# A change to a kernel

A Trainium2 kernel in raw Bass. Each change is traced through the code before it is run; then its result is given, and at the end why.

## The inputs

From the reference program:

~~~python
kernel_name = 'mk_adj_resnorm_d2_adj_256_8a5bd3'
~~~

The reference program's inputs, by name, type and shape:

~~~text
x: float32 [8, 2048, 256]
adj: int32 [2048, 2048]
L0_gnn_Wq: float32 [256, 256]
L0_gnn_bq: float32 [256]
L0_gnn_Wk: float32 [256, 256]
L0_gnn_bk: float32 [256]
L0_gnn_Wv: float32 [256, 256]
L0_gnn_bv: float32 [256]
L0_gnn_Wo: float32 [256, 256]
L0_gnn_bo: float32 [256]
L0_gnn_gamma: float32 [256]
L0_gnn_beta: float32 [256]
L1_gnn_W: float32 [256, 256]
L1_gnn_a: float32 [512, 1]
~~~

## The kernel

This version passes the check below. Parts that the changes do not touch are left out, as marked.

~~~python
from contextlib import ExitStack
import concourse.bass as bass
from concourse import mybir
ALU = mybir.AluOpType
ACT = mybir.ActivationFunctionType
F32 = mybir.dt.float32
BF16 = mybir.dt.bfloat16
I32 = mybir.dt.int32
I8 = mybir.dt.int8
P = 128
HEADS = 4
CLIP = 10.0
EPS = 1e-5
# ... lines 14 to 18 left out
def layer0(nc, x, xT, adjT, wqT, wkT, wvT, woT, bq, bk, bv, bo, gamma, beta, x1):
    B, N, F = x.shape
    KB = F // P
    DH = F // HEADS
    PAIRS = HEADS // 2
    JB = N // P
    NC = N // CW
    T = CW // P
    STEPS = NC * JB
    HALF = P // 2
    QUAD = P // HEADS
    HALVES = DH // QUAD
    LIM = CLIP * DH ** 0.5
    SJ = SEG // P
    SEGS = STEPS // SJ
    CSEGS = JB // SJ
    CTX_LAG, DEN_LAG, NORM_LAG = 3, 3, 5
    VU = JB // 2
    assert SJ == 2 and NC == 4 and JB == 16 and B >= 2 and HALVES == 2 and T == 4
# ... lines 38 to 42 left out
    NEXT = {48: ("q", 0, 0), 49: ("q", 0, 1), 52: ("k", 0, 0), 57: ("k", 0, 1), 58: ("k", 1, 0), 59: ("k", 1, 1),
            60: ("v", 0), 61: ("v", 1), 62: ("v", 2), 63: ("v", 3)}
    assert not set(uses) & set(NEXT)
    order = sorted([*uses, *NEXT])
    PRJ = len(order)
    FIRST = len(NEXT)
    LAST = B * PRJ
    def count(b, per, n=0):
        i, s = b
        return i * per + (s * per + n)
# ... lines 53 to 56 left out
    def back(b, n, per):
        return (b, n) if n >= 0 else ((b[0], b[1] - 1), n + per)
    def use_number(b, n, more):
        skipped = 0 if more else sum(other < n for other in NEXT)
        return count(b, PRJ, FIRST + order.index(n) - skipped)
    def use_at(b, n, more):
        if n in uses:
            return b, uses[n]
        return (following(b), NEXT[n]) if more and n in NEXT else None
# ... lines 66 to 75 left out
    with ExitStack() as ctx:
        def sb(name, shape, dt=F32):
            return ctx.enter_context(nc.sbuf_tensor(name, shape, dt))
        def sem(name):
            return ctx.enter_context(nc.semaphore(name))
        clip_hi = sb("clip_hi", [P, JB, N], I8)
        x_cols = sb("x_cols", [P, KB, N])
        k_cols = sb("k_cols", [P, PAIRS, N])
        v_rows = sb("v_rows", [P, JB, F])
        q_cols = sb("q_cols", [P, 2, PAIRS, CW])
        probs = sb("probs", [P, RING, HEADS, CW])
        psums = sb("psums", [P, 2, HEADS, CW])
        inv_den = sb("inv_den", [P, 2, CW])
        seg_ctx = sb("seg_ctx", [P, 2, HALVES, CW])
        ctx_t = sb("ctx_t", [P, 2, HALVES, CW])
        x_rows = sb("x_rows", [P, 2, T, F])
        res = sb("res", [P, 2, T, F])
        wq = sb("wq", [P, KB, F])
        wk = sb("wk", [P, KB, F])
        wv = sb("wv", [P, KB, F])
# ... lines 96 to 102 stand in the diff
        ones = sb("ones", [P, QUAD])
        bn = sb("bn", [P, 2, T, 6])
        mv = sb("mv", [P, 2, T, 2])
        var_eps = sb("var_eps", [P, 2, T])
        tick = sb("tick", [P, 1])
        minus_half = sb("minus_half", [P, T])
        rstd = sb("rstd", [P, 2, T])
        nmr = sb("nmr", [P, 2, T])
        sc_ps = ctx.enter_context(nc.psum_tensor("sc_ps", [P, PAIRS, 2, CW], F32))
        ctx_ps = ctx.enter_context(nc.psum_tensor("ctx_ps", [P, HALVES, CW], F32))
# ... lines 113 to 118 stand in the diff
        s_xT = sem("x_cols_loaded")
        s_x = [sem("x_rows_loaded0"), sem("x_rows_loaded1")]
        s_xfree = sem("x_rows_used")
        s_fill = sem("slot_filled")
        s_read = sem("slot_read")
        s_k = sem("k_ready")
        s_v = sem("v_ready")
        s_prj = sem("prj_filled")
        s_prjfree = sem("prj_read")
        s_q = sem("q_ready")
        s_exp = sem("probs_ready")
        s_pv = sem("context_added")
        s_pool = sem("segment_summed")
        s_den = sem("den_ready")
        s_ln = sem("den_logged")
        s_inv = sem("den_inverted")
# ... lines 135 to 139 left out
        s_ag = [sem("mean_var_1"), sem("mean_var_2")]
        s_ve = [sem("var_eps_1"), sem("var_eps_2")]
        s_pw = [sem("rstd_1"), sem("rstd_2")]
        s_rs = [sem("nmr_1"), sem("nmr_2")]
        s_n = [sem("normed_1"), sem("normed_2")]
        s_gam = sem("times_gamma")
# ... lines 146 to 149 left out
        def quad(h):
            return slice(QUAD * h, QUAD * h + QUAD)
# ... lines 152 to 155 left out
        def _(sp):
            for w, d in ((wk, wkT), (wv, wvT), (wq, wqT), (wo, woT)):
                sp.dma_start(w[:, :, :], d.rearrange("(k p) o -> p k o", p=P)).then_inc(s_w, 16)
# ... lines 159 to 171 left out
                             res[:, c % 2, :, :]).then_inc(s_x1[c % 2], 16)
            def chunk(b, c, prev, more):
                if prev == 2:
                    store_x1(*back(b, c - 2, NC))
                load_rows(b, c)
                if c == 2 and more:
                    sp.wait_ge(s_prj, use_number(b, LAST_Q, more) + 1)
                    sp.dma_start(x_cols[:, :, :], batch_of(xT, following(b))
                                 .rearrange("(k p) n -> p k n", p=P)).then_inc(s_xT, 16)
            def tail(b):
                store_x1(b, NC - 2)
                store_x1(b, NC - 1)
                for s in s_x1:
                    sp.wait_ge(s, 16 + 16 * B * NC // 2)
            run(sp, lambda: None, chunk, tail)
        @block.gpsimd
        def _(pool):
            pool.memset(ones[:, :], 1.0).then_inc(s_ones, 1)
# ... lines 190 to 200 stand in the diff
                    pair = slice(2 * p, 2 * p + 2)
                    pool.wait_ge(s_exp, count(b, PAIRS * STEPS, PAIRS * (SJ * q + 1) + p + 1))
                    pool.tensor_tensor(psums[:, q % 2, pair, :], probs[:, (SJ * q) % RING, pair, :],
                                       probs[:, (SJ * q + 1) % RING, pair, :], ALU.add).then_inc(s_pool, 1)
            def add_segment(b, q):
                c, k = divmod(q, CSEGS)
                pool.wait_ge(s_norm, count(b, SEGS, 2 + q + 1))
                pool.wait_ge(s_acc, count(b, SEGS, 2 + q))
                if k == 0:
                    pool.sem_inc(s_acc, 1)
                    return
                pool.tensor_tensor(ctx_t[:, c % 2, :, :], ctx_t[:, c % 2, :, :], seg_ctx[:, q % 2, :, :],
                                   ALU.add).then_inc(s_acc, 1)
            def chunk(b, c, prev, more):
                for k in range(CSEGS):
                    q = c * CSEGS + k
                    if prev or q >= 2:
                        add_segment(*back(b, q - 2, SEGS))
# ... lines 219 to 225 stand in the diff
                for q in range(SEGS - 2, SEGS):
                    add_segment(b, q)
                inverse_deviation(b, NC - 1, 0)
                inverse_deviation(b, NC - 1, 1)
# ... lines 230 to 240 stand in the diff
                act.activation(k_cols[:, p, c * CW:(c + 1) * CW], prj_ps[:, :], ACT.Identity,
                               bias=bk_c[:, p:p + 1]).then_inc(s_k, 1)
                act.wait_ge(s_k, count(b, PAIRS * NC, PAIRS * c + p + 1))
                act.sem_inc(s_prjfree, 1)
            def take_q(b, c, p):
                act.activation(q_cols[:, c % 2, p, :], prj_ps[:, :], ACT.Identity,
# ... lines 247 to 263 stand in the diff
                               scale=rstd[:, which, t:t + 1], bias=nmr[:, which, t:t + 1])\
                   .then_inc(s_n[which], 1)
            def invert(b, q):
                act.wait_ge(s_den, count(b, SEGS, 2 + q + 1))
                act.wait_ge(s_norm, count(b, SEGS, q + 1))
                act.activation(inv_den[:, q % 2, :], den_ps[:, :], ACT.Ln).then_inc(s_ln, 1)
                act.wait_ge(s_ln, count(b, SEGS, 1 + q + 1))
                act.activation(inv_den[:, q % 2, :], inv_den[:, q % 2, :], ACT.Exp, scale=-1.0)\
                   .then_inc(s_inv, 1)
            def prologue():
                for u, n in enumerate(NEXT):
                    take((0, 0), NEXT[n], u)
            def chunk(b, c, prev, more):
                for j in range(JB):
                    n = c * JB + j
                    for p in range(PAIRS):
                        pair = slice(2 * p, 2 * p + 2)
                        act.wait_ge(s_read, count(b, PAIRS * STEPS, 2 + PAIRS * n + p + 1))
                        act.activation(probs[:, n % RING, pair, :], probs[:, n % RING, pair, :], ACT.Exp,
                                       scale=DH ** -0.5).then_inc(s_exp, 1)
                        at = PAIRS * j + p
                        if prev and at in (23, 24, 25, 26):
                            norm(*back(b, c - 1, NC), at - 23, 0)
                        if prev == 2 and at in (9, 10, 11, 12):
                            norm(*back(b, c - 2, NC), at - 9, 1)
                    used = use_at(b, n, more)
                    if used:
                        take(*used, use_number(b, n, more))
                    if n % SJ == 1 and (prev or n >= DEN_LAG):
                        at, m = back(b, n - DEN_LAG, STEPS)
                        invert(at, m // SJ)
            def tail(b):
# ... lines 296 to 298 left out
                for which in range(2):
                    for t in range(T):
                        norm(b, NC - 1, t, which)
            run(act, prologue, chunk, tail)
        @block.tensor
        def _(pe):
            pe.sem_inc(s_pv, RING)
            pe.sem_inc(s_den, 2)
            pe.sem_inc(s_ln, 1)
            pe.wait_ge(s_w, 160)
            pe.wait_ge(s_ones, 1)
            def project(b, use, number):
                kind, *which = use
                pe.wait_ge(s_prjfree, number + 1)
                if kind == "k":
                    c, p = which
                    for k in range(KB):
                        last = pe.matmul(prj_ps[:, :], wk[:, k, p * P:(p + 1) * P],
                                         x_cols[:, k, c * CW:(c + 1) * CW], start=(k == 0), stop=(k == KB - 1))
                if kind == "q":
                    c, p = which
                    for k in range(KB):
                        last = pe.matmul(prj_ps[:, :], wq[:, k, p * P:(p + 1) * P],
                                         x_cols[:, k, c * CW:(c + 1) * CW], start=(k == 0), stop=(k == KB - 1))
                if kind == "v":
                    g, = which
                    for t in range(2):
                        for k in range(KB):
                            last = pe.matmul(prj_ps[:, t * F:(t + 1) * F],
                                             x_cols[:, k, (2 * g + t) * P:(2 * g + t + 1) * P], wv[:, k, :],
                                             start=(k == 0), stop=(k == KB - 1))
                if kind == "o":
                    (at, c), t = b, which[0]
                    if t == 0:
                        pe.wait_ge(s_acc, count(at, SEGS, 2 + CSEGS * (c + 1)))
                    for z in range(HALVES):
                        last = pe.matmul(prj_ps[:, 0:F], ctx_t[:, c % 2, z, t * P:(t + 1) * P], wo[:, z, :],
                                         start=(z == 0), stop=(z == HALVES - 1))
                last.then_inc(s_prj, 1)
            def scores(b, n):
                c, j = divmod(n, JB)
                if j == 0:
                    pe.wait_ge(s_q, count(b, PAIRS * NC, PAIRS * (c + 1)))
                if c == 0 and j % T == 0:
                    pe.wait_ge(s_k, count(b, PAIRS * NC, PAIRS * (j // T + 1)))
                for p in range(PAIRS):
                    pe.wait_ge(s_read, count(b, PAIRS * STEPS, PAIRS * n + p + 1))
                    for hh in range(2):
                        rows = head_rows(hh)
                        last = pe.matmul(sc_ps[:, p, hh, :], k_cols[rows, p, j * P:(j + 1) * P],
                                         q_cols[rows, c % 2, p, :], start=True, stop=True)
                    last.then_inc(s_fill, 1)
            def context(b, n):
                c, j = divmod(n, JB)
                q = n // SJ
                if c == 0 and j % 2 == 0:
                    pe.wait_ge(s_v, count(b, VU, j // 2 + 1))
                if n % SJ == 0:
                    pe.wait_ge(s_norm, count(b, SEGS, q + 2))
                pe.wait_ge(s_exp, count(b, PAIRS * STEPS, PAIRS * (n + 1)))
                for z in range(HALVES):
                    for h in range(HEADS):
                        at = h * DH + z * QUAD
                        last = pe.matmul(ctx_ps[quad(h), z, :], v_rows[:, j, at:at + QUAD],
                                         probs[:, n % RING, h, :], start=(n % SJ == 0), stop=(n % SJ == SJ - 1))
                last.then_inc(s_pv, 1)
            def denominator(b, q):
                pe.wait_ge(s_pool, count(b, PAIRS * SEGS, RING + PAIRS * (q + 1)))
                pe.wait_ge(s_ln, count(b, SEGS, q + 1))
                for h in range(HEADS):
# ... lines 369 to 377 stand in the diff
                    scores(b, n)
                    used = use_at(b, n, more)
                    if used:
                        of, use = used
                        if n == min(NEXT):
                            pe.wait_ge(s_xT, count(b, 16, 32))
                        if use[0] != "o":
                            project(of, use, use_number(b, n, more))
                        elif prev:
                            project(back(b, c - 1, NC), use, use_number(b, n, more))
                        elif use[1] == 0:
                            pe.wait_ge(s_prjfree, use_number(b, n, more) + 1)
                            pe.sem_inc(s_prj, T)
                    if n % SJ == 1 and (prev or n >= DEN_LAG):
                        at, m = back(b, n - DEN_LAG, STEPS)
                        denominator(at, m // SJ)
                    if prev or n >= CTX_LAG:
                        context(*back(b, n - CTX_LAG, STEPS))
            def tail(b):
                context(b, STEPS - 3)
                denominator(b, SEGS - 1)
                context(b, STEPS - 2)
                context(b, STEPS - 1)
                for t in range(T):
                    project((b, NC - 1), ("o", t), LAST + t)
            run(pe, prologue, chunk, tail)
        @block.vector
        def _(dve):
            dve.sem_inc(s_read, 2)
            dve.sem_inc(s_prjfree, 1)
            dve.sem_inc(s_norm, 2)
# ... lines 409 to 421 stand in the diff
                dve.wait_ge(s_pv, count(b, STEPS, RING + SJ * (q + 1)))
                if k == 0:
                    to = ctx_t[:, c % 2, :, :]
                else:
                    dve.wait_ge(s_acc, count(b, SEGS, q + 1))
                    to = seg_ctx[:, q % 2, :, :]
                dve.tensor_tensor(to, ctx_ps[:, :, :], inv_den[:, q % 2, :][:, None, :].broadcast_to([P, HALVES, CW]),
                                  ALU.mult).then_inc(s_norm, 1)
            def add_bo(b, c, half):
                two = slice(2 * half, 2 * half + 2)
                if half == 0:
                    dve.wait_ge(s_x[c % 2], count(b, 16 * (NC // 2), 16 * (c // 2 + 1)))
                    dve.wait_ge(s_x1[c % 2], count(b, 16 * (NC // 2), 16 * (c // 2 + 1)))
                dve.tensor_tensor(res[:, c % 2, two, :], x_rows[:, c % 2, two, :],
                                  bo_r[:, None, :].broadcast_to([P, 2, F]), ALU.add).then_inc(s_xb, 1)
            def add_beta(b, c, half):
                two = slice(2 * half, 2 * half + 2)
                dve.wait_ge(s_xb, count(b, 2 * NC, 2 * c + 2))
                dve.tensor_tensor(x_rows[:, c % 2, two, :], x_rows[:, c % 2, two, :],
                                  beta_r[:, None, :].broadcast_to([P, 2, F]), ALU.add).then_inc(s_xbeta, 1)
            def add_projection(b, c, t, number):
                dve.wait_ge(s_prj, number + 1)
                dve.wait_ge(s_xb, count(b, 2 * NC, 2 * c + 2))
                dve.tensor_tensor(res[:, c % 2, t, :], prj_ps[:, 0:F], res[:, c % 2, t, :], ALU.add)\
                   .then_inc(s_prjfree, 1)
                dve.wait_ge(s_prjfree, 1 + number + 1)
                dve.bn_stats(bn[:, 0, t, :], res[:, c % 2, t, :]).then_inc(s_bn[0], 1)
            def stats(b, c, t):
                dve.wait_ge(s_z, count(b, 2 * NC, 2 * c + 1 + t // 2))
# ... lines 451 to 467 stand in the diff
                dve.tensor_tensor(res[:, c % 2, two, :], res[:, c % 2, two, :],
                                  gamma_r[:, None, :].broadcast_to([P, 2, F]), ALU.mult).then_inc(s_gam, 1)
            def add_x(b, c, half):
                two = slice(2 * half, 2 * half + 2)
                dve.wait_ge(s_gam, count(b, 2 * NC, 2 * c + 1 + half))
                dve.wait_ge(s_xbeta, count(b, 2 * NC, 2 * c + 1 + half))
                dve.tensor_tensor(res[:, c % 2, two, :], res[:, c % 2, two, :],
                                  x_rows[:, c % 2, two, :], ALU.add).then_inc(s_z, 1)
                if half == 1:
                    dve.wait_ge(s_z, count(b, 2 * NC, 2 * c + 2))
                    dve.sem_inc(s_xfree, 1)
            def clip_piece(i):
                c, q = divmod(i, 4)
                dve.wait_ge(s_adj[i % 4], 16 * (i // 4 + 1))
                piece = stage[:, i % 4, :]
                dve.tensor_scalar(piece, piece, 0, int(2 * LIM), ALU.not_equal, ALU.mult).then_inc(s_flag, 1)
                dve.wait_ge(s_flag, 2 * i + 1)
                dve.tensor_scalar(clip_hi[:, 4 * q:4 * q + 4, c * CW:(c + 1) * CW],
                                  piece.rearrange("p (a i) -> p a i", a=4), -LIM, None, ALU.add)\
# ... lines 487 to 497 stand in the diff
                c, j = divmod(n, JB)
                pair = slice(2 * p, 2 * p + 2)
                dve.wait_ge(s_fill, count(b, PAIRS * STEPS, PAIRS * n + p + 1))
                if p == 0:
                    dve.wait_ge(s_pv, count(b, STEPS, n + 1))
                if n % SJ == 0:
                    dve.wait_ge(s_pool, count(b, PAIRS * SEGS, n + p + 1))
                dve.scalar_tensor_tensor(
                    out=probs[:, n % RING, pair, :], in0=sc_ps[:, p, :, :], scalar=-LIM,
                    in1=clip_hi[:, j, c * CW:(c + 1) * CW][:, None, :].broadcast_to([P, 2, CW]),
                    op0=ALU.max, op1=ALU.min).then_inc(s_read, 1)
            def chunk(b, c, prev, more):
                before = back(b, c - 1, NC)
                for j in range(JB):
                    n = c * JB + j
                    if n % SJ == 1 and (prev or n >= NORM_LAG):
                        at, m = back(b, n - NORM_LAG, STEPS)
# ... lines 515 to 546 stand in the diff
                            dve.wait_ge(s_prj, use_number(b, n, more) + 1)
# ... lines 548 to 556 stand in the diff
                    normalise(b, q)
# ... lines 558 to 564 stand in the diff
                    add_x(b, c, half)
# ... lines 566 to 572 stand in the diff
    KB = F // P
    JB = N // P
    NC = N // CW
    T = CW // P
    STEPS = NC * JB
    ERING = 8
    AHEAD = 3
    OUT_BANKS = 6
    TU, WU, SU = KB * NC, JB, NC
    USES = TU + WU + SU
    uses_at = [1 + u for u in range(TU)] + [10 + 27 * j // JB for j in range(JB)] \
        + [37 + 2 * c for c in range(NC)]
    TAKEN = 4
    assert len(uses_at) == USES and uses_at[-1] + TAKEN < STEPS - AHEAD
    def uses_in(n):
        return [u for u, at in enumerate(uses_at) if at == n]
    assert NC * T == JB and B % 2 == 0 and B >= 4
# ... lines 590 to 595 left out
    def count(b, per, n=0):
        i, s = b
        return i * (2 * per) + (s * per + n)
# ... lines 599 to 617 left out
    with ExitStack() as ctx:
        def sb(name, shape, dt=F32):
            return ctx.enter_context(nc.sbuf_tensor(name, shape, dt))
        def sem(name):
            return ctx.enter_context(nc.semaphore(name))
# ... lines 623 to 643 left out
        mv = sb("mv1", [P, T, 2])
        var_eps = sb("var_eps1", [P, T])
# ... lines 646 to 649 left out
        rstd = sb("rstd1", [P, T])
        nmr = sb("nmr1", [P, T])
# ... lines 652 to 655 left out
        prep_ps = ctx.enter_context(nc.psum_tensor("prep_ps", [P, 2, CW], F32))
        out_ps = ctx.enter_context(nc.psum_tensor("out_ps", [P, OUT_BANKS, CW], F32))
        s_w = sem("b_weights_loaded")
# ... lines 659 to 685 left out
        s_ag = sem("b_mean_var")
        s_ve = sem("b_var_eps")
        s_pw = sem("b_rstd")
        s_rs = sem("b_nmr")
# ... lines 690 to 694 left out
        def _(sp):
            sp.dma_start(w_ext[:, :, 1:F + 1], W.rearrange("(k p) o -> p k o", p=P)).then_inc(s_w, 16)
            for r, i in ((a1_r, 0), (a2_r, 1)):
                sp.dma_start(r[:, :], a.rearrange("(s o) one -> s (o one)", s=2)[i].partition_broadcast(P))\
                  .then_inc(s_w, 16)
# ... lines 700 to 720 left out
            def steps(b, chunks, prev, more):
                for c in chunks:
                    if c == 1 and more and not (isinstance(b[0], int) and 2 * b[0] + b[1] + 2 >= B):
                        sp.wait_ge(s_prep, count(following(b), USES, TU))
                        load_x((b[0], b[1] + 2))
                    if not prev:
                        continue
                    before = chunk_before(b, c)
                    store_chunk(*before)
                    if more or c + 1 < NC:
                        sp.wait_ge(s_r, count(before[0], NC, before[1] + 1))
# ... lines 732 to 738 left out
        def _(pool):
# ... lines 740 to 746 left out
            def reduce(b):
                p = b[1] % 2
                pool.wait_ge(s_best, count(b, JB, JB))
                pool.tensor_tensor(pool_tick[:, :], minus_half[:, 0:1], minus_half[:, 1:2], ALU.add)
                pool.partition_all_reduce(low[:, p, :], best[:, p, :], P, bass.bass_isa.ReduceOp.max)\
                    .then_inc(s_all, 1)
            def add_mask(b, c, j):
# ... lines 754 to 756 left out
                pool.tensor_tensor(tile, tile, mask[:, j, c * CW:(c + 1) * CW], ALU.add).then_inc(s_logp, 1)
            def less_one(b, c):
                pool.wait_ge(s_xr[c % 2], count(b, 16 * (NC // 2), 16 * (c // 2 + 1)))
                pool.tensor_tensor(x_res[:, c % 2, :, :], x_res[:, c % 2, :, :],
                                   one[:, :, None].broadcast_to([P, T, F]), ALU.subtract).then_inc(s_x1r, 1)
            def residual(b, c):
                pool.wait_ge(s_elu, count(b, NC, c + 1))
                pool.wait_ge(s_x1r, count(b, NC, c + 1))
                pool.tensor_tensor(h[:, c % 2, :, :], h[:, c % 2, :, :], x_res[:, c % 2, :, :], ALU.add)\
                    .then_inc(s_r, 1)
            def inverse_deviation(b, c):
                pool.wait_ge(s_ve, count(b, NC, c + 1))
                pool.tensor_tensor(rstd[:, :], var_eps[:, :], minus_half[:, :], ALU.pow).then_inc(s_pw, 1)
# ... lines 770 to 777 left out
            def steps(b, chunks, prev, more):
                for c in chunks:
                    if c == NC - 1 and more:
                        reduce(following(b))
                    if prev:
                        less_one(*chunk_before(b, c))
                    for j in ON_POOL:
                        if j == 13 and prev:
                            inverse_deviation(*chunk_before(b, c))
                        add_mask(b, c, j)
                        if j == 5 and prev:
# ... lines 789 to 798 left out
        def _(act):
            act.sem_inc(s_prepread, 2)
            act.preload_act_table_set("exp_and_others")
            act.wait_ge(s_w, 48)
            def take(b, u):
# ... lines 804 to 815 left out
                act.activation(dst, src, ACT.Copy).then_inc(s_prepread, 1)
# ... lines 817 to 836 left out
            def norm_h(b, c, t):
                if t == 0:
                    act.wait_ge(s_rs, count(b, NC, c + 1))
                act.activation(h[:, c % 2, t, :], h[:, c % 2, t, :], ACT.Identity,
                               scale=rstd[:, t:t + 1], bias=nmr[:, t:t + 1]).then_inc(s_y, 1)
# ... lines 842 to 846 left out
            def steps(b, chunks, prev, more):
                for c in chunks:
                    before = chunk_before(b, c)
                    for j in range(JB):
# ... lines 851 to 853 left out
                        elif more:
# ... lines 855 to 861 left out
                        for u in uses_in(n - TAKEN) if more else ():
                            take(following(b), u)
                        if prev and j == 2:
                            scale_h(*before)
                        if prev and j == 4:
                            exp_h(*before)
                        if prev and 13 <= j < 13 + T // 2:
                            norm_h(*before, 2 * (j - 13))
                            norm_h(*before, 2 * (j - 13) + 1)
# ... lines 871 to 877 left out
        def _(pe):
            pe.sem_inc(s_mm, ERING)
            pe.wait_ge(s_id, 5)
            pe.wait_ge(s_wa, 2 * KB + KB)
            def prepare(b, u):
# ... lines 883 to 885 left out
                if u < TU:
                    k, g = divmod(u, NC)
                    for t in range(T):
                        last = pe.transpose(prep_ps[:, u % 2, t * P:(t + 1) * P],
                                            x_in[:, g * T + t, k * P:(k + 1) * P], ident[:, :])
                elif u < TU + WU:
# ... lines 892 to 894 left out
                    for k in range(KB):
                        last = pe.matmul(prep_ps[:, u % 2, 0:F + 1], x_cols[:, k, j * P:(j + 1) * P],
                                         w_ext[:, k, :], start=(k == 0), stop=(k == KB - 1))
                else:
                    c = u - TU - WU
                    for k in range(KB):
                        last = pe.matmul(prep_ps[:, u % 2, :], wa1_b[:, k, :],
                                         x_cols[:, k, c * CW:(c + 1) * CW],
                                         start=(k == 0), stop=(k == KB - 1))
                last.then_inc(s_prep, 1)
# ... lines 905 to 909 left out
            def steps(b, chunks, prev, more):
                p = b[1] % 2
                for c in chunks:
                    for j, ts in order:
# ... lines 914 to 922 left out
                        for t in ts:
                            last = pe.matmul(out_ps[:, bank(c, t), 0:F + 1],
                                             e[:, n % ERING, t * P:(t + 1) * P], wh[:, p, j, 1:F + 2],
                                             start=(j == 0), stop=(j == JB - 1))
                        if T - 1 in ts:
                            last.then_inc(s_mm, 1)
                            for u in uses_in(n) if more else ():
# ... lines 930 to 932 left out
        def _(dve):
            dve.sem_inc(s_h, 2 * T)
            for s in s_st:
                dve.sem_inc(s, 16)
            dve.wait_ge(s_w, 48)
            for k in range(KB):
                for i, (row, dst) in enumerate(((a1_r, wa1[:, k:k + 1]), (a2_r, w_ext[:, k, 0:1]))):
                    dve.tensor_tensor_reduce(out=trash[:, 2 * k + i, :], in0=w_ext[:, k, 1:F + 1], in1=row[:, :],
                                             scale=1.0, scalar=0.0, op0=ALU.mult, op1=ALU.add,
# ... lines 942 to 944 left out
            for k in range(KB):
                dve.tensor_scalar(wa1_b[:, k, :], a1_r[:, 0:P], 0.0, wa1[:, k:k + 1], ALU.mult, ALU.add)\
                   .then_inc(s_wa, 1)
            def mask_piece(i):
                q, c = divmod(i, NC)
                dve.wait_ge(s_adj[i % 4], 16 * (i // 4 + 1))
                dve.tensor_scalar(mask[:, 4 * q:4 * q + 4, c * CW:(c + 1) * CW],
                                  stages[i % 4].rearrange("p (a i) -> p a i", a=4),
                                  0, -BIG, ALU.is_le, ALU.mult).then_inc(s_mask, 1)
            def fifths(b):
                p = b[1] % 2
                dve.wait_ge(s_prepread, count(b, USES, 2 + TU + WU))
                dve.tensor_scalar(s_fifth[:, p, :], wh[:, p, :, 0], ALPHA, None, ALU.mult)\
                   .then_inc(s_fifths, 1)
            def maximum(b, j):
                p = b[1] % 2
                dve.wait_ge(s_prepread, count(b, USES, 2 + TU + j + 1))
                if j == 0:
                    dve.tensor_scalar(best[:, p, :], mask[:, 0, :], wh[:, p, 0, 0:1], None, ALU.add)\
                       .then_inc(s_best, 1)
                else:
                    dve.wait_ge(s_best, count(b, JB, j))
                    dve.scalar_tensor_tensor(out=best[:, p, :], in0=mask[:, j, :], scalar=wh[:, p, j, 0:1],
                                             in1=best[:, p, :], op0=ALU.add, op1=ALU.max).then_inc(s_best, 1)
            def row_operation(b, k):
                p = b[1] % 2
                if k == 0:
                    dve.wait_ge(s_prepread, count(b, USES, 2 + USES))
                    dve.wait_ge(s_all, count(b, 1, 1))
                    dve.tensor_tensor(low[:, p, :], low[:, p, :], s_row[:, :], ALU.add).then_inc(s_rows, 1)
                if k == 1:
                    dve.wait_ge(s_rows, count(b, 4, 1))
                    dve.scalar_tensor_tensor(out=low[:, p, :], in0=low[:, p, :], scalar=ALPHA, in1=low[:, p, :],
                                             op0=ALU.mult, op1=ALU.max).then_inc(s_rows, 1)
                if k == 2:
                    dve.wait_ge(s_rows, count(b, 4, 2))
                    dve.tensor_tensor(best[:, p, :], s_row[:, :], low[:, p, :], ALU.subtract).then_inc(s_rows, 1)
                if k == 3:
                    dve.scalar_tensor_tensor(out=low[:, p, :], in0=s_row[:, :], scalar=ALPHA, in1=low[:, p, :],
                                             op0=ALU.mult, op1=ALU.subtract).then_inc(s_rows, 1)
# ... lines 985 to 988 left out
            def elu(b, c):
                dve.wait_ge(s_en, count(b, NC, c + 1))
                dve.scalar_tensor_tensor(out=h[:, c % 2, :, :], in0=h[:, c % 2, :, :], scalar=0.0,
                                         in1=neg[:, :, :], op0=ALU.max, op1=ALU.add).then_inc(s_elu, 1)
            def stats(b, c, t):
                dve.wait_ge(s_r, count(b, NC, c + 1))
                dve.bn_stats(bn[:, t, :], h[:, c % 2, t, :]).then_inc(s_bn, 1)
            def variance(b, c):
                dve.wait_ge(s_bn, count(b, NC * T, T * (c + 1)))
                dve.memset(tick[:, :], 0.0)
                for t in range(T):
                    dve.bn_aggr(mv[:, t, :], bn[:, t, :]).then_inc(s_ag, 1)
                dve.wait_ge(s_ag, count(b, NC * T, T * (c + 1)))
                dve.tensor_scalar(var_eps[:, :], mv[:, :, 1], EPS, None, ALU.add).then_inc(s_ve, 1)
            def offset(b, c):
                dve.wait_ge(s_pw, count(b, NC, c + 1))
                dve.scalar_tensor_tensor(out=nmr[:, :], in0=mv[:, :, 0], scalar=-1.0, in1=rstd[:, :],
                                         op0=ALU.mult, op1=ALU.mult).then_inc(s_rs, 1)
# ... lines 1007 to 1020 left out
            def larger_side(b, n):
# ... lines 1022 to 1027 left out
                dve.scalar_tensor_tensor(out=tile, in0=best[:, p, c * CW:(c + 1) * CW],
                                         scalar=wh[:, p, j, 0:1], in1=tile, op0=ALU.add, op1=ALU.max)\
                   .then_inc(s_max, 1)
            def steps(b, chunks, prev, more):
                for c in chunks:
                    before = chunk_before(b, c)
                    for j in range(JB):
# ... lines 1035 to 1038 left out
                        elif more:
                            larger_side(following(b), 0)
                        if j in ON_DVE:
                            dve.wait_ge(s_max, count(b, STEPS, n + 1))
                            dve.tensor_tensor(tile, tile, mask[:, j, c * CW:(c + 1) * CW], ALU.add)\
                               .then_inc(s_log, 1)
                        if prev and j == 2:
                            invert(*before)
                        if prev and j == 6:
                            elu(*before)
                        if prev and j == 10:
                            for t in range(T):
                                stats(*before, t)
                        if prev and j == 11:
                            variance(*before)
                        if prev and j == 13:
                            offset(*before)
                        if more:
# ... lines 1057 to 1063 left out
            def tail(b):
                c = NC - 1
                invert(b, c)
                elu(b, c)
                for t in range(T):
                    stats(b, c, t)
                variance(b, c)
                offset(b, c)
            run(dve, steps, prologue, tail)
def build(nc, x, xT, adjT, wqT, wkT, wvT, woT, bq, bk, bv, bo, gamma, beta, W, a, out):
    x1 = nc.dram_tensor("x1", tuple(x.shape), F32, kind="Internal").ap()
    layer0(nc, x, xT, adjT, wqT, wkT, wvT, woT, bq, bk, bv, bo, gamma, beta, x1)
    layer1(nc, x1, adjT, W, a, out)
def kernel(x, adj, L0_gnn_Wq, L0_gnn_bq, L0_gnn_Wk, L0_gnn_bk, L0_gnn_Wv, L0_gnn_bv, L0_gnn_Wo, L0_gnn_bo,
           L0_gnn_gamma, L0_gnn_beta, L1_gnn_W, L1_gnn_a):
    import numpy as np
    import concourse.bacc as bacc
    from concourse.bass_utils import run_bass_kernel_spmd
    x = np.asarray(x)
    arrays = {
# ... lines 1084 to 1090 stand in the diff
    arrays = {name: np.ascontiguousarray(v) for name, v in arrays.items()}
    nc = bacc.Bacc("TRN2", target_bir_lowering=False, num_devices=1, dynamic_dma_scratch_size=8192)
    args = [nc.dram_tensor(f"in_{name}", v.shape, mybir.dt.from_np(v.dtype), kind="ExternalInput").ap()
            for name, v in arrays.items()]
    out = nc.dram_tensor("out_0", x.shape, F32, kind="ExternalOutput").ap()
    build(nc, *args, out)
    r = run_bass_kernel_spmd(nc, [{f"in_{name}": v for name, v in arrays.items()}], core_ids=[0])
    return r.results[0]["out_0"]
~~~

## The check

Each version is built for the chip and then run in the instruction-level simulator with its race detector on. The run must end, and the outputs must be finite and agree with the reference within bounds. A version can fail by a data race, a semaphore race, a deadlock, NaN or inf, wrong values, a read of memory that it has not written, or a refusal by the build. The simulator fills memory that was never written with NaN and refuses most reads of bytes that still belong to an earlier tile. The race detector takes semaphore waits and drains, with what follows from them, as order. Queue order serves between TensorE's matmuls and transposes, except in the row-tile case below; on another engine it does not order a compute instruction's write after an earlier compute instruction's read, whatever the distance. It also counts as data races, when nothing orders them, two engines on one PSUM bank and 32-partition quadrant, reads included; two matmuls from different row tiles of one tiling mode into one bank and quadrant; and two Pool instructions in which different Q7 cores both read or both write the same 16 partitions, the cores being counted from each operand's start partition. A wait on an engine's compute instruction covers its earlier compute instructions. Most reads of SBUF or PSUM bytes last written under another tensor's name are refused, padding included.

## Change 1, to the kernel above

~~~diff
--- before.py
+++ after.py
@@ -96,7 +96,8 @@
         wo = sb("wo", [P, KB, F])
         bq_c = sb("bq_c", [P, PAIRS])
         bk_c = sb("bk_c", [P, PAIRS])
-        bv_r = sb("bv_r", [P, F])
+        bv_c = sb("bv_c", [P, HALVES])
+        bv_w = sb("bv_w", [P, HALVES, P])
         bo_r = sb("bo_r", [P, F])
         gamma_r = sb("gamma_r", [P, F])
         beta_r = sb("beta_r", [P, F])
@@ -113,6 +114,7 @@
         den_ps = ctx.enter_context(nc.psum_tensor("den_ps", [P, CW], F32))
         prj_ps = ctx.enter_context(nc.psum_tensor("prj_ps", [P, CW], F32))
         s_w = sem("weights_loaded")
+        s_bo = sem("bo_with_bv")
         s_adj = [sem(f"adj_loaded{i}") for i in range(4)]
         s_flag = sem("adj_flagged")
         s_ones = sem("ones_set")
@@ -190,11 +192,20 @@
             pool.memset(minus_half[:, :], -0.5).then_inc(s_ones, 1)
             pool.wait_ge(s_ones, 2)
             pool.sem_inc(s_acc, 2)
+            for s in s_rs:
+                pool.sem_inc(s, 1)
             pool.sem_inc(s_pool, RING)
             def inverse_deviation(b, c, which):
+                pool.wait_ge(s_ag[which], count(b, NC * T, T * (c + 1)))
+                pool.tensor_scalar(var_eps[:, which, :], mv[:, which, :, 1], EPS, None, ALU.add)\
+                    .then_inc(s_ve[which], 1)
                 pool.wait_ge(s_ve[which], count(b, NC, c + 1))
                 pool.tensor_tensor(rstd[:, which, :], var_eps[:, which, :], minus_half[:, :], ALU.pow)\
                     .then_inc(s_pw[which], 1)
+                pool.wait_ge(s_pw[which], count(b, NC, c + 1))
+                pool.scalar_tensor_tensor(out=nmr[:, which, :], in0=mv[:, which, :, 0], scalar=-1.0,
+                                          in1=rstd[:, which, :], op0=ALU.mult, op1=ALU.mult)\
+                    .then_inc(s_rs[which], 1)
             def sum_segment(b, q):
                 pool.wait_ge(s_den, count(b, SEGS, q + 1))
                 for p in range(PAIRS):
@@ -219,7 +230,7 @@
                     sum_segment(b, q)
                     if k == 4 and prev:
                         inverse_deviation(*back(b, c - 1, NC), 0)
-                    if k == 0 and prev == 2:
+                    if k == 1 and prev == 2:
                         inverse_deviation(*back(b, c - 2, NC), 1)
             def tail(b):
                 inverse_deviation(b, NC - 2, 1)
@@ -230,11 +241,12 @@
             run(pool, lambda: None, chunk, tail)
         @block.scalar
         def _(act):
-            for t, d in ((bv_r, bv), (bo_r, bo), (gamma_r, gamma), (beta_r, beta)):
+            for t, d in ((bo_r, bo), (gamma_r, gamma), (beta_r, beta)):
                 act.dma_start(t[:, :], d.partition_broadcast(P)).then_inc(s_w, 16)
             with nc.allow_non_contiguous_dma(reason="256 biases, once"):
                 act.dma_start(bq_c[:, :], bq.rearrange("(k p) -> p k", p=P)).then_inc(s_w, 16)
                 act.dma_start(bk_c[:, :], bk.rearrange("(k p) -> p k", p=P)).then_inc(s_w, 16)
+                act.dma_start(bv_c[:, :], bv.rearrange("(z p) -> p z", p=P)).then_inc(s_w, 16)
             act.preload_act_table_set("natural_log_exp_and_others")
             act.wait_ge(s_w, 160)
             def take_k(b, c, p):
@@ -247,17 +259,24 @@
                                bias=bq_c[:, p:p + 1]).then_inc(s_q, 1)
                 act.wait_ge(s_q, count(b, PAIRS * NC, PAIRS * c + p + 1))
                 act.sem_inc(s_prjfree, 1)
+            def take_v(b, g):
+                act.activation(v_rows[:, 2 * g:2 * g + 2, :], prj_ps[:, :].rearrange("p (t f) -> p t f", f=F),
+                               ACT.Copy).then_inc(s_v, 1)
+                act.wait_ge(s_v, count(b, VU, g + 1))
+                act.sem_inc(s_prjfree, 1)
             def take(of, use, number):
                 kind, *which = use
-                if kind in "kq":
+                if kind in "kqv":
                     act.wait_ge(s_prj, number + 1)
+                if kind == "v":
+                    take_v(of, *which)
                 if kind == "k":
                     take_k(of, *which)
                 if kind == "q":
                     take_q(of, *which)
             def norm(b, c, t, which):
                 if t == 0:
-                    act.wait_ge(s_rs[which], count(b, NC, c + 1))
+                    act.wait_ge(s_rs[which], count(b, NC, 1 + c + 1))
                     if which == 1:
                         act.wait_ge(s_z, count(b, 2 * NC, 2 * c + 2))
                 act.activation(res[:, c % 2, t, :], res[:, c % 2, t, :], ACT.Identity,
@@ -369,9 +388,15 @@
                     last = pe.matmul(den_ps[quad(h), :], ones[:, :], psums[:, q % 2, h, :], start=True, stop=True)
                 last.then_inc(s_den, 1)
             def prologue():
+                pe.wait_ge(s_bo, HALVES)
+                for z in range(HALVES):
+                    last = pe.matmul(den_ps[:, 0:F], bv_w[:, z, :], wo[:, z, :],
+                                     start=(z == 0), stop=(z == HALVES - 1))
+                last.then_inc(s_bo, 1)
                 pe.wait_ge(s_xT, 16)
                 for u, n in enumerate(NEXT):
                     project(None, NEXT[n], u)
+                pe.wait_ge(s_bo, HALVES + 2)
             def chunk(b, c, prev, more):
                 for j in range(JB):
                     n = c * JB + j
@@ -409,13 +434,14 @@
             dve.sem_inc(s_xfree, 2)
             for s in s_x1:
                 dve.sem_inc(s, 16)
-            def take_v(b, g, number):
-                dve.wait_ge(s_prj, number + 1)
-                dve.tensor_tensor(v_rows[:, 2 * g:2 * g + 2, :],
-                                  prj_ps[:, :].rearrange("p (t f) -> p t f", f=F),
-                                  bv_r[:, None, :].broadcast_to([P, 2, F]), ALU.add).then_inc(s_v, 1)
-                dve.wait_ge(s_v, count(b, VU, g + 1))
-                dve.sem_inc(s_prjfree, 1)
+            def bias_with_bv():
+                dve.wait_ge(s_ones, 1)
+                for z in range(HALVES):
+                    dve.tensor_scalar(bv_w[:, z, :].rearrange("p (g m) -> p g m", g=P // QUAD),
+                                      ones[:, None, :].broadcast_to([P, P // QUAD, QUAD]),
+                                      bv_c[:, z:z + 1], float(CSEGS), ALU.mult, ALU.mult).then_inc(s_bo, 1)
+                dve.wait_ge(s_bo, HALVES + 1)
+                dve.tensor_tensor(bo_r[:, :], den_ps[:, 0:F], bo_r[:, :], ALU.add).then_inc(s_bo, 1)
             def normalise(b, q):
                 c, k = divmod(q, CSEGS)
                 dve.wait_ge(s_inv, count(b, SEGS, q + 1))
@@ -451,17 +477,10 @@
                 dve.bn_stats(bn[:, 1, t, :], res[:, c % 2, t, :]).then_inc(s_bn[1], 1)
             def variance(b, c, which):
                 dve.wait_ge(s_bn[which], count(b, NC * T, T * (c + 1)))
+                dve.wait_ge(s_rs[which], count(b, NC, 1 + c))
                 dve.memset(tick[:, :], 0.0)
                 for t in range(T):
                     dve.bn_aggr(mv[:, which, t, :], bn[:, which, t, :]).then_inc(s_ag[which], 1)
-                dve.wait_ge(s_ag[which], count(b, NC * T, T * (c + 1)))
-                dve.tensor_scalar(var_eps[:, which, :], mv[:, which, :, 1], EPS, None, ALU.add)\
-                   .then_inc(s_ve[which], 1)
-            def offset(b, c, which):
-                dve.wait_ge(s_pw[which], count(b, NC, c + 1))
-                dve.scalar_tensor_tensor(out=nmr[:, which, :], in0=mv[:, which, :, 0], scalar=-1.0,
-                                         in1=rstd[:, which, :], op0=ALU.mult, op1=ALU.mult)\
-                   .then_inc(s_rs[which], 1)
             def times_gamma(b, c, half):
                 two = slice(2 * half, 2 * half + 2)
                 dve.wait_ge(s_n[0], count(b, NC * T, T * c + 2 * (half + 1)))
@@ -487,11 +506,8 @@
                    .then_inc(s_flag, 1)
             def prologue():
                 dve.wait_ge(s_w, 160)
+                bias_with_bv()
                 for i in range(NC * 4):
-                    if i < FIRST:
-                        kind, *which = NEXT[list(NEXT)[i]]
-                        if kind == "v":
-                            take_v((0, 0), *which, i)
                     clip_piece(i)
                 dve.wait_ge(s_flag, 2 * NC * 4)
             def clip(b, n, p):
@@ -515,32 +531,24 @@
                         normalise(at, m // SJ)
                     for p in range(PAIRS):
                         clip(b, n, p)
-                        at = PAIRS * j + p
-                        if prev:
-                            if at in (0, 1):
-                                add_bo(*before, at)
-                            if at == 8 and prev == 2:
-                                offset(*back(b, c - 2, NC), 1)
-                            if at in (14, 16):
-                                add_beta(*before, (at - 14) // 2)
-                            if at == 18:
-                                variance(*before, 0)
-                            if at == 22:
-                                offset(*before, 0)
-                            if at in (26, 28):
-                                times_gamma(*before, (at - 26) // 2)
-                            if at in (27, 29):
-                                add_x(*before, (at - 27) // 2)
-                            if at in (29, 30):
-                                stats(*before, 2 * (at - 29))
-                                stats(*before, 2 * (at - 29) + 1)
-                            if at == 31:
-                                variance(*before, 1)
+                    if prev == 2 and j in (0, 1):
+                        stats(*back(b, c - 2, NC), 2 * j)
+                        stats(*back(b, c - 2, NC), 2 * j + 1)
+                    if prev and j in (2, 3):
+                        add_bo(*before, j - 2)
+                    if prev == 2 and j == 2:
+                        variance(*back(b, c - 2, NC), 1)
+                    if prev and j in (4, 10):
+                        add_beta(*before, (j - 4) // 6)
+                    if prev and j == 9:
+                        variance(*before, 0)
+                    if prev and j in (14, 15):
+                        add_x(*before, j - 14)
+                    if prev and j in (13, 14):
+                        times_gamma(*before, j - 13)
                     used = use_at(b, n, more)
                     if used:
                         of, (kind, *which) = used
-                        if kind == "v":
-                            take_v(of, *which, use_number(b, n, more))
                         if kind == "o" and prev:
                             add_projection(*before, *which, use_number(b, n, more))
                         if kind == "o" and not prev and which[0] == T - 1:
@@ -548,9 +556,11 @@
                             dve.sem_inc(s_prjfree, T)
             def tail(b):
                 c = NC - 1
+                for t in range(T):
+                    stats(b, c - 1, t)
                 add_bo(b, c, 0)
                 add_bo(b, c, 1)
-                offset(b, c - 1, 1)
+                variance(b, c - 1, 1)
                 add_beta(b, c, 0)
                 add_beta(b, c, 1)
                 for q in range(SEGS - 2, SEGS):
@@ -558,7 +568,6 @@
                 for t in range(T):
                     add_projection(b, c, t, LAST + t)
                 variance(b, c, 0)
-                offset(b, c, 0)
                 for half in range(2):
                     times_gamma(b, c, half)
                 for half in range(2):
@@ -566,7 +575,6 @@
                 for t in range(T):
                     stats(b, c, t)
                 variance(b, c, 1)
-                offset(b, c, 1)
             run(dve, prologue, chunk, tail)
 def layer1(nc, x1, adjT, W, a, out):
     B, N, F = x1.shape
@@ -1084,7 +1092,7 @@
         "x": x, "xT": x.transpose(0, 2, 1), "adjT": np.asarray(adj).T,
         "wqT": np.asarray(L0_gnn_Wq).T, "wkT": np.asarray(L0_gnn_Wk).T,
         "wvT": np.asarray(L0_gnn_Wv).T, "woT": np.asarray(L0_gnn_Wo).T.reshape(HEADS, 2, -1, x.shape[2]).transpose(1, 0, 2, 3).reshape(x.shape[2], -1),
-        "bq": np.asarray(L0_gnn_bq), "bk": np.asarray(L0_gnn_bk), "bv": np.asarray(L0_gnn_bv),
+        "bq": np.asarray(L0_gnn_bq), "bk": np.asarray(L0_gnn_bk), "bv": np.asarray(L0_gnn_bv).reshape(HEADS, 2, -1).transpose(1, 0, 2).reshape(-1),
         "bo": np.asarray(L0_gnn_bo), "gamma": np.asarray(L0_gnn_gamma), "beta": np.asarray(L0_gnn_beta),
         "W": np.asarray(L1_gnn_W), "a": np.asarray(L1_gnn_a),
     }
~~~

### Trace

1. The hunks, in order.
 - SBUF: `bv_r` (1024 B) goes; `bv_c` [P,2] and `bv_w` [P,2,128] (8 + 1024 B) come.
 - Semaphore `s_bo` is added.
 - Pool: `s_rs` gets an initial 1. `inverse_deviation` gains the `var_eps` and `nmr` writes. The `which`=1 call moves from k=0 to k=1.
 - ACT: DMAs for `bo_r`, `gamma_r`, `beta_r`, then `bv_c`. `take_v` arrives, and `norm` waits one higher on `s_rs`.
 - PE prologue: two matmuls into `den_ps[:, 0:F]`.
 - DVE: `take_v` and `offset` go, `bias_with_bv` arrives, and `variance` is shortened. The chunk schedule and the tail are rearranged.
 - Host: `bv` is permuted.

2. Is the algebra right? Each segment is divided by its own denominator, and `CSEGS` = 16/2 = 8 segments are added. Weights sum to 1 in each, so the value bias adds 8·bv to the context. The code folds `float(CSEGS)` = 8.0 times bv through `wo` into `bo_r`. `woT` rows are permuted to (z, head, d), 2×4×32, and `bv` gets `reshape(HEADS, 2, -1).transpose(1, 0, 2)`, the same order. `"(z p) -> p z"` puts element z·128+p beside `wo[p, z, :]`. All 128 columns of `bv_w[:, z, :]` are equal, so each output partition gets the same 256-value row. The values agree.

3. Does `s_w` still reach 160? SP gives 4·16 = 64. ACT gives three broadcasts and three column loads, 6·16 = 96. The total is 160, so `dve.wait_ge(s_w, 160)` covers `bv_c` and `bo_r`, and PE's own wait covers `wo`.

4. Prologue handshake. DVE waits `s_ones` ≥ 1, which is the `ones` memset, then makes two `tensor_scalar` writes, giving `s_bo` = 2. PE waits 2, runs the matmuls and makes it 3. DVE waits `HALVES + 1` = 3, adds, and makes it 4. PE waits 4 before any `denominator`. No level can be met by a different increment. PE runs its ten projections before the wait for 4, but these write `prj_ps`. The four tensors fill 4+2+1+1 = 8 banks, so DVE reading `den_ps` shares no bank with them. The group has start on z=0 and stop on z=1, in 256 columns of one bank. The DVE add has one PSUM input and writes SBUF fp32.

5. `add_bo` later reads `bo_r`, written by the same DVE. The Trainium skill's VectorE page says that the pipeline flush does not make such a read safe. `dve.wait_ge(s_flag, 2 * NC * 4)` waits on later DVE instructions and so covers the add.

6. `take_v` on ACT. ACT waits `s_prj` ≥ number+1, copies PSUM to `v_rows`, waits `s_v` and raises `s_prjfree`. In the prologue, uses 0–9 are all ACT's. PE's project u waits for u+1, and DVE's initial 1 starts the chain.
 Could the copy overwrite values still being read? At n=60 (g=0) the slots j=0,1 were last read by context 48 and 49, issued on PE before project 60. At n=63 (g=3), j=6,7 were read at 54 and 55. MATMULs complete in order, so `s_prj` covers these. PE's `s_v` wait counts eight per batch, unchanged.

7. Can PE and ACT block each other at 57..63? From 58 on, PE's project(n) needs ACT's take(n-1), after exp(n-1), which needs clip(n-1) and thus context(n-1-RING). PE has already issued context(n-4). `RING` is not printed, but slot use needs more than `CTX_LAG` = 3, so nothing waits forward.

8. `variance` and `mv`. DVE now waits `s_rs` ≥ 1+c before overwriting `mv`: value 1 is Pool's initial increment, and for c=1 value 2 is the `nmr` of c=0. That `nmr` instruction is Pool's last reader of `mv`. Pool waits `s_ag` for T·(c+1), and ACT waits 1+c+1. The counts agree, also across batches with NC per batch.
 Within Pool, `s_ve` orders `var_eps` before `pow`, and `s_pw` orders `rstd` before `nmr`. The next `rstd` write follows the last `nmr` read through `s_rs` → DVE → `s_ag`.

9. Who protects `nmr` from ACT's earlier reads, now that Pool writes it? For `which`=0, `variance(c)` at j=9 follows `times_gamma(c-1)`, which waited for `s_n[0]` at 4c; Pool inherits that through `s_ag`. For `which`=1, Pool holds a wait of its own. The norm of chunk m-1 runs at ACT positions 9–12 of chunk m+1. Pool writes for m at k=1 of chunk m+2, after `sum_segment` waited on `s_exp` for j=3, a later ACT instruction. In the tail, the last `which`=1 write follows `times_gamma(NC-1)`, hence `norm(NC-1, t, 0)`. Lines 296–298 of ACT's tail are left out; they precede that norm.

10. DVE schedule. Stats for c-2 come at j=0 (t=0,1) and j=1 (t=2,3), after that chunk's `add_x` at j=14,15 of the chunk before. `variance(..,1)` at j=2 feeds Pool k=1, and ACT needs it at position 9 (j=4). Pool's k=1 needs `s_norm` from j=3, `s_exp` of j=3 and the previous last segment's denominator from PE step 1. None waits for ACT position 9.
 For `which`=0, DVE j=9, Pool k=4 (exp of j=9) and ACT position 23 (j=11) follow in that order. Norm t=3 is at j=13. `times_gamma` at 13 and 14 needs norms 2 and 4. At j=14 `add_x(0)` needs the gamma of j=13; at j=15 `add_x(1)` needs that of j=14.

11. `add_bo` moves from j=0 to j=2,3, while `add_projection` waits `s_xb` for 2c+2. Could an "o" use come earlier? `uses` is left out, but project o with t=0 waits for all eight segments in `s_acc`. The last needs context of the previous chunk's final step, issued after the project slot of step 2. A running earlier version therefore has "o" at j≥3, and at j=3 `add_bo` stands before it. The old `variance` at j=9 before its use slot bounds the last one at j≤8, so the new j=9 also finds four `s_bn`.

12. Were removed waits guarding other bytes? `bn` is rewritten a chunk later. `add_x` waits on `s_gam`, and in the tail `add_projection` waits on its own `s_prjfree`; both follow the `bn_aggr` reads. Tail stats of c-1 follow `add_x` of the last chunk; `variance(b, c-1, 1)` precedes everything that ACT and Pool await from it.

13. Operand legality. Pool's new operands are all SBUF, [P,4] from partition 0, so each core keeps its own 16 partitions. The Trainium skill does not say whether Pool takes `scalar_tensor_tensor`; this stays a small risk of refusal. SBUF grows by about 8 bytes before padding.

14. Weighing. No fault was found. The riskiest new access is Pool writing `nmr[:, 1]` after ACT's earlier read, closed by `pool.wait_ge(s_exp, ...)` in `sum_segment`. The remaining doubt lies in Pool's new opcode and the unprinted `uses`. The forecast is a pass.

Verdict before the run: it passes the check (chance of passing: 84 in 100).

### Result

The version was refused by the build.

~~~text
ValueError: I-290: Engine Pool is invalid for TensorScalarPtr instruction. Must be DVE. A scalar_tensor_tensor runs only on the Vector engine (DVE), and the compiler refuses the program. Use nc.vector.scalar_tensor_tensor
  line 241, in _: run(pool, lambda: None, chunk, tail)
  line 69, in run: chunk((0, 0), c, c, True)
  line 232, in chunk: inverse_deviation(*back(b, c - 1, NC), 0)
  line 206, in inverse_deviation: pool.scalar_tensor_tensor(out=nmr[:, which, :], in0=mv[:, which, :, 0], scalar=-1.0,
~~~

## Trying a fix

Step 13 named this refusal as its risk. I-290 rejects Pool's `scalar_tensor_tensor` into `nmr` in `inverse_deviation`, a TensorScalarPtr instruction that must be DVE. The repair needs -mean·rstd from accepted Pool instructions, keeping one increment each on `s_ve`, `s_pw` and `s_rs`.

~~~diff
--- before.py
+++ after.py
@@ -198,4 +198,5 @@
             def inverse_deviation(b, c, which):
                 pool.wait_ge(s_ag[which], count(b, NC * T, T * (c + 1)))
+                pool.tensor_scalar(nmr[:, which, :], mv[:, which, :, 0], -1.0, None, ALU.mult)
                 pool.tensor_scalar(var_eps[:, which, :], mv[:, which, :, 1], EPS, None, ALU.add)\
                     .then_inc(s_ve[which], 1)
@@ -204,6 +205,5 @@
                     .then_inc(s_pw[which], 1)
                 pool.wait_ge(s_pw[which], count(b, NC, c + 1))
-                pool.scalar_tensor_tensor(out=nmr[:, which, :], in0=mv[:, which, :, 0], scalar=-1.0,
-                                          in1=rstd[:, which, :], op0=ALU.mult, op1=ALU.mult)\
+                pool.tensor_tensor(nmr[:, which, :], nmr[:, which, :], rstd[:, which, :], ALU.mult)\
                     .then_inc(s_rs[which], 1)
             def sum_segment(b, q):
~~~

Pool now negates the mean with `tensor_scalar`, a form the build had just accepted for `var_eps`, and multiplies by `rstd` with `tensor_tensor`. The `s_ve` wait covers the earlier negation. The first `nmr` write comes sooner, but still after `s_ag` and `sum_segment`, which order ACT's old reads. Counts and SBUF stay unchanged. The main risk is a race or deadlock in the moved DVE schedule that the refusal hid. Chance of passing: 83 in 100.

The patched version passed the check.

The run confirms that Pool's `tensor_scalar` and `tensor_tensor` pass the whole check, with the moved DVE schedule and the bias folding still in; it was not run on a chip. The patch cures the fault for the check and keeps the change's division of work. It adds no wait. It gives up the single fused instruction: Pool now runs two for `nmr`. No other printed place needs the mend.

## Why change 1 failed

The deciding rule comes from the build's message: a `scalar_tensor_tensor` runs only on the Vector engine. Before the change DVE's `offset` computed `nmr`, and of these statistics Pool computed only `rstd`, a `pow` in a `tensor_tensor`, so the rule was met. The refusal came while the Pool program was being generated; no semaphore value or memory order plays a part in it.

On a chip. The build refuses this version, so no program exists and nothing reaches a chip.

The trace in hindsight. Step 13 had the deciding instruction and left it as "a small risk of refusal". It checked memory and partitions, which do not decide whether the engine takes the opcode, and step 14 then let "No fault was found" outweigh the open question at 84 percent.

The printed code gave a warning, though not a proof. Every other printed `scalar_tensor_tensor` stands on `dve`, among them the removed `offset` and the second layer's `offset`, while the printed elementwise arithmetic on Pool before the change is `tensor_tensor`. In the second layer's normalisation statistics Pool computes only the `pow` and leaves `nmr` to DVE. That split should have raised the risk well above small.

The sums recounted in steps 3 and 4 hold: 64 + 96 = 160 for `s_w`, and 8 PSUM banks. Step 9's order for `nmr` also serves the patched version, whose first write to `nmr` stands before the `pow`, yet after the same `s_ag` wait and the same earlier `sum_segment`.

To carry over. When a change moves arithmetic from DVE to Pool, check each opcode against the engine before tracing its semaphores: a `scalar_tensor_tensor` is refused on Pool, while the same result built from a `tensor_scalar` and a `tensor_tensor` was accepted here.
